# A change to a kernel

A Trainium2 kernel in Tile for eight cores. Each change is traced through the code before it is run; then its result is given, and at the end why.

## The inputs

From the reference program:

~~~python
kernel_name = 'mk_vit_tower_d1_tok_img1024_r4_361add'
~~~

The reference program's inputs, by name, type and shape, before any split over the cores:

~~~text
x: bfloat16 [16, 1, 1024, 256]
L0_tok_W1: bfloat16 [256, 128]
L0_tok_b1: bfloat16 [128]
L0_tok_W2: bfloat16 [128, 1]
L0_tok_b2: bfloat16 [1]
L0_attn_W_k: bfloat16 [256, 256]
L0_attn_W_v: bfloat16 [256, 256]
L0_attn_W_q: bfloat16 [256, 256]
L0_ffn_W1: bfloat16 [8, 1024, 256]
L0_ffn_b1: bfloat16 [8, 1024]
L0_ffn_W2: bfloat16 [8, 256, 1024]
L0_ffn_b2: bfloat16 [8, 256]
~~~

## The kernel

This version passes the check below.

~~~python
import concourse.bass as bass
import concourse.tile as tile
from concourse import mybir
from concourse.libnrt import PhysicalAddress, get_dma_mask_from_physical, logical_to_physical_core_id
from concourse.masks import make_identity
F32 = mybir.dt.float32
BF = mybir.dt.bfloat16
AF = mybir.ActivationFunctionType
OP = mybir.AluOpType
ET = mybir.EngineType
T = 16
D = 256
NH = 16
HW = 1024
def input_shard_spec():
    c = ("core_a", "core_b", "hbm")
    return {
        "x": (None, None, c, None),
        "L0_ffn_W1": (c, None, None),
        "L0_ffn_b1": (c, None),
        "L0_ffn_W2": (c, None, None),
        "L0_ffn_b2": (c, None),
    }
def kernel(tc, ins, outs):
    nc = tc.nc
    x = ins["x"]
    out = outs[0]
    PE, ACT, DVE, POOL = nc.tensor, nc.scalar, nc.vector, nc.gpsimd
    BATCHES = [(0, 2), (2, 4), (4, 6)] + [(u, u + 1) for u in range(6, T)]
    GROUPS = [(u, u + 2) for u in range(0, 8, 2)] + [(u, u + 1) for u in range(8, T)]
    from contextlib import ExitStack
    with ExitStack() as es:
        es.enter_context(nc.allow_low_precision(reason="bf16 state and activations"))
        cp = es.enter_context(tc.sbuf_pool(name="const", bufs=1))
        sp = es.enter_context(tc.sbuf_pool(name="state", bufs=2))
        wp = es.enter_context(tc.sbuf_pool(name="work", bufs=2))
        xs = cp.tile([128, T, D], BF, name="xs")
        xv = x[:, 0, :, :].rearrange("t b d -> b t d")
        wn = cp.tile([128, 3, 2, D], BF, name="wn")
        w1 = cp.tile([128, 8, D], BF, name="w1")
        w2 = cp.tile([128, 2, 1024], BF, name="w2")
        b1 = cp.tile([128, 8], BF, name="b1")
        b2 = cp.tile([128, D], BF, name="b2")
        def ldx(eng, i):
            eng.dma_start(out=xs[:, 4 * i:4 * i + 4, :], in_=xv[:, 4 * i:4 * i + 4, :])
        def ldw(eng, i):
            nm = ("L0_attn_W_k", "L0_attn_W_q", "L0_attn_W_v")[i]
            eng.dma_start(out=wn[:, i], in_=ins[nm][:, :].rearrange("(c p) d -> p c d", p=128))
        ident = cp.tile([128, 128], BF, name="ident")
        nident = cp.tile([128, 128], BF, name="nident")
        eps = cp.tile([128, 1], F32, name="eps")
        sel = cp.tile([128, 128], BF, name="sel")
        mhalf = cp.tile([128, 4], F32, name="mhalf")
        scr = cp.tile([128, 1], F32, name="scr")
        wT = cp.tile([128, 2, 3 * D], BF, name="wT")
        xT = cp.tile([128, 2, T * 128], BF, name="xT")
        cdiag = cp.tile([128, 128], BF, name="cdiag")
        coff = cp.tile([128, 128], BF, name="coff")
        dg = cp.tile([128, T, 128], BF, name="dg")
        ev = cp.tile([128, T], F32, name="ev")
        vr = cp.tile([128, T], F32, name="vr")
        sd = cp.tile([128, T], F32, name="sd")
        wr = cp.tile([128, 2, 3 * D], BF, name="wr")
        qs = cp.tile([128, T, D], BF, name="qs")
        kn = cp.tile([128, T, D], BF, name="kn")
        mr = cp.tile([128, 2 * D], BF, name="mr")
        mg = cp.tile([128, 2 * D], BF, name="mg")
        cg = cp.tile([128, D], BF, name="cg")
        mall = cp.tile([128, 8, 2 * D], BF, name="mall")
        call = cp.tile([128, 8, D], BF, name="call")
        ybuf = cp.tile([128, T, D], BF, name="ybuf")
        recv = [cp.tile([128, 7, t1 - t0, D], BF, name=f"recv{t0}") for (t0, t1) in BATCHES]
        hbuf = cp.tile([128, T, D], BF, name="hbuf")
        st = cp.tile([128, T, 6], F32, name="st")
        mv = cp.tile([128, T, 2], F32, name="mv")
        rs = cp.tile([128, T], F32, name="rs")
        ks = cp.tile([128, T, 32], F32, name="ks")
        st2 = cp.tile([128, T, 6], F32, name="st2")
        mv2 = cp.tile([128, T, 2], F32, name="mv2")
        ve2 = cp.tile([128, T], F32, name="ve2")
        rs2 = cp.tile([128, T], F32, name="rs2")
        w2T = cp.tile([128, 8, D], BF, name="w2T")
        kb = cp.tile([128, T, D], BF, name="kb")
        kr = cp.tile([128, T, 32], BF, name="kr")
        groups = [list(range(8))]
        es.enter_context(tc.manual_schedule(engines={ET.PE, ET.Activation, ET.DVE, ET.Pool}))
        POOL.memset(b2[:], 0.0)
        for i in range(2):
            nc.sync.dma_start(out=xs[:, 2 * i:2 * i + 2, :], in_=xv[:, 2 * i:2 * i + 2, :])
        ldw(nc.scalar, 0)
        ldx(nc.scalar, 1)
        ldw(nc.sync, 2)
        ldw(nc.sync, 1)
        ldx(nc.sync, 2)
        ldx(nc.sync, 3)
        nc.sync.dma_start(out=w2[:], in_=ins["L0_ffn_W2"][0].rearrange("(c p) o -> p c o", p=128))
        nc.sync.dma_start(out=w1[:], in_=ins["L0_ffn_W1"][0].rearrange("(c p) d -> p c d", p=128))
        nc.sync.dma_start(out=b1[:], in_=ins["L0_ffn_b1"][0].rearrange("(c p) -> p c", p=128))
        nc.sync.dma_start(out=b2[0:1, :], in_=ins["L0_ffn_b2"][:, :])
        DVE.memset(eps[:], 1e-5)
        ACT.activation(scr[:], eps[:], AF.Sqrt)
        make_identity(nc, ident[:])
        DVE.tensor_scalar(nident[:], ident[:], -1.0, None, OP.mult)
        POOL.memset(coff[:], -1.0 / D)
        DVE.tensor_tensor(cdiag[:], ident[:], coff[:], OP.add)
        POOL.memset(sel[:], 0.0)
        POOL.memset(sel[0:1, :], 1.0)
        POOL.memset(mhalf[:], -0.5)
        POOL.memset(cg[:], 0.0)
        def rstt(b):
            DVE.scalar_tensor_tensor(ks[:, 4 * b:4 * b + 4, :], sd[:, 4 * b:4 * b + 4].unsqueeze(2).broadcast_to([128, 4, 32]), 1e-6, ks[:, 4 * b:4 * b + 4, :], OP.mult, OP.add)
            DVE.tensor_tensor(ks[:, 4 * b:4 * b + 4, :], ks[:, 4 * b:4 * b + 4, :], sd[:, 4 * b:4 * b + 4].unsqueeze(2).broadcast_to([128, 4, 32]), OP.mult)
        def rstt_pool(b):
            k3 = ks[:, 4 * b:4 * b + 4, :]
            POOL.tensor_tensor(k3, k3, sd[:, 4 * b:4 * b + 4].unsqueeze(2).broadcast_to([128, 4, 32]), OP.mult)
            POOL.tensor_tensor(k3, k3, ev[:, 4 * b:4 * b + 4].unsqueeze(2).broadcast_to([128, 4, 32]), OP.add)
        def rrec(b, t0=0, t1=4):
            DVE.reciprocal(kr[:, 4 * b + t0:4 * b + t1, :].rearrange("p t n -> p (t n)"), ks[:, 4 * b + t0:4 * b + t1, :].rearrange("p t n -> p (t n)"))
        def knmul(b, t0=0, t1=4):
            n = t1 - t0
            DVE.tensor_tensor(
                kn[:, 4 * b + t0:4 * b + t1, :].rearrange("p t (c j n) -> p (t c) j n", c=2, j=8),
                kb[:, 4 * b + t0:4 * b + t1, :].rearrange("p t (c j n) -> p (t c) j n", c=2, j=8),
                kr[:, 4 * b + t0:4 * b + t1, :].rearrange("p t (c n) -> p (t c) n", c=2).unsqueeze(2).broadcast_to([128, 2 * n, 8, NH]),
                OP.mult)
        def diag(t, eng):
            if eng is POOL:
                POOL.tensor_tensor(dg[:, t, :], nident[:], vr[:, t:t + 1].broadcast_to([128, 128]), OP.mult)
            elif eng is ACT:
                ACT.activation(dg[:, t, :], nident[:], AF.Copy, scale=vr[:, t:t + 1])
            else:
                DVE.tensor_scalar(dg[:, t, :], nident[:], vr[:, t:t + 1], None, OP.mult)
        p1 = es.enter_context(tc.psum_pool(name="p1", bufs=1))
        def bank(name):
            return p1.tile([128, 512], F32, name=name)
        rot = {"a": 0, "b": 0}
        ROT = {"a": ("A0", "A1", "z"), "b": ("sqp", "qp", "pt", "dps0")}
        def rbank(r):
            rot[r] += 1
            return bank(ROT[r][(rot[r] - 1) % len(ROT[r])])
        def bfv(t):
            return t[:].bitcast(BF)
        if True:
            POOLSQ = (0, 1, 3, 5)
            ACTSQ = (2,)
            pks = {}
            sqs = {}
            wps = {}
            def wtr(m):
                wps[m] = bfv(rbank("a"))[:, 0:512].rearrange("p (a c b) -> p a c b", a=2, c=2)
                for kc in range(2):
                    for c in range(2):
                        PE.transpose(wps[m][:, kc, c, :], wn[:, m, c, kc * 128:(kc + 1) * 128], ident[:])
            def wcp(m, kc, eng):
                o_ = wr[:, kc, m * D:(m + 1) * D].rearrange("p (c j n) -> p c j n", c=2, j=8)
                i_ = wps[m][:, kc].rearrange("p c (n j) -> p c j n", j=8)
                (ACT.copy if eng is ACT else DVE.tensor_copy)(o_, i_)
            def wcen(m):
                p = rbank("b")[:].rearrange("p (a c) -> p a c", a=2)
                for kc in range(2):
                    for k2 in range(2):
                        PE.matmul(p[:, kc, :], (cdiag if k2 == kc else coff)[:], wr[:, k2, m * D:(m + 1) * D], start=k2 == 0, stop=k2 == 1)
                wps[m] = p
            def wfin(m):
                ACT.copy(wT[:, :, m * D:(m + 1) * D], wps[m])
            def m_trans0(nm, u):
                p = bfv(bank(nm)).rearrange("p (u c h i) -> p u c h i", u=2, c=2, h=2)
                for v in range(2):
                    for c in range(2):
                        for hc in range(2):
                            PE.transpose(p[:, v, c, hc, :], w2[:, hc, (2 * (u + v) + c) * 128:(2 * (u + v) + c + 1) * 128], ident[:])
                wps[10 + u] = p
            def m_tcopy(u, eng=None):
                v = u % 2
                (DVE.tensor_copy if eng is DVE else ACT.copy)(w2T[:, 2 * u:2 * u + 2, :].rearrange("p c (h o) -> p c h o", h=2), wps[10 + u - v][:, v])
            def stats(u):
                for t in (2 * u, 2 * u + 1):
                    DVE.bn_stats(st[:, t, :], xs[:, t, :])
            def aggr(u):
                for t in (2 * u, 2 * u + 1):
                    DVE.bn_aggr(mv[:, t, :], st[:, t, :])
            def vareps(a, b):
                DVE.tensor_scalar(vr[:, a:b], mv[:, a:b, 1], 1e-5, None, OP.add)
            def stdv(a, b):
                ACT.activation(sd[:, a:b], vr[:, a:b], AF.Sqrt)
            pts0 = {}
            def xtr(u):
                pts0[u] = bfv(rbank("a"))[:, 0:512].rearrange("p (a c b) -> p a c b", a=2, c=2)
                for i in range(2):
                    for kc in range(2):
                        PE.transpose(pts0[u][:, i, kc, :], xs[:, 2 * u + i, kc * 128:(kc + 1) * 128], ident[:])
            def xcp(u, eng):
                o_ = xT[:, :, 2 * u * 128:(2 * u + 2) * 128].rearrange("p k (i b) -> p i k b", i=2)
                (ACT.copy if eng is ACT else DVE.tensor_copy)(o_, pts0[u])
            def kproj(u):
                pk = rbank("b")[:].rearrange("p (a c) -> p a c", a=2)
                for i in range(2):
                    t = 2 * u + i
                    for kc in range(2):
                        PE.matmul(pk[:, i, :], xT[:, kc, t * 128:(t + 1) * 128], wT[:, kc, 0:D], start=kc == 0, stop=kc == 1)
                pks[u] = pk
            def kcopy(u):
                ACT.copy(kb[:, 2 * u:2 * u + 2, :], pks[u])
                sqs[u] = hbuf[:, 2 * u:2 * u + 2, :]
                kv = kb[:, 2 * u:2 * u + 2, :]
                if u in ACTSQ:
                    ACT.activation(sqs[u], pks[u], AF.Square)
                else:
                    if u in POOLSQ:
                        POOL.tensor_tensor(sqs[u], kv, kv, OP.mult)
            def dsq(u):
                kv = kb[:, 2 * u:2 * u + 2, :]
                DVE.tensor_tensor(sqs[u], kv, kv, OP.mult)
            kps = {}
            def kred(b):
                kp = rbank("a")[:, 0:128]
                for i in range(2):
                    sv = sqs[2 * b + i].rearrange("p t (c j n) -> p j t c n", c=2, j=8)
                    for j in range(8):
                        PE.matmul(kp[:, i * 64:(i + 1) * 64].rearrange("p (t c n) -> p t c n", t=2, c=2), ident[:], sv[:, j], start=j == 0 and i == 0, stop=j == 7, skip_group_check=True)
                kps[b] = kp
            def ksqrt(b):
                ACT.activation(ks[:, 4 * b:4 * b + 4, :].rearrange("p t n -> p (t n)"), kps[b], AF.Sqrt)
            warm = bank("dps1")
            def fill2(n):
                w = bank("A0")
                for i in range(n):
                    PE.matmul(w[:, 0:128], ident[:], nident[:], start=True, stop=True, skip_group_check=True)
            def fill(n):
                for i in range(n):
                    PE.matmul(warm[:, 0:128], ident[:], nident[:], start=True, stop=True, skip_group_check=True)
            fill(14)
            xtr(0)
            stats(0)
            xcp(0, DVE)
            wtr(0)
            wcp(0, 0, ACT)
            wcp(0, 1, DVE)
            xtr(1)
            fill(2)
            xcp(1, DVE)
            wcen(0)
            wfin(0)
            aggr(0)
            xtr(2)
            xcp(2, DVE)
            wtr(2)
            wcp(2, 0, ACT)
            wcp(2, 1, ACT)
            kproj(0)
            kcopy(0)
            stats(1)
            for u in range(1, 8):
                if u == 4:
                    aggr(2)
                    aggr(3)
                if u == 5:
                    aggr(4)
                    aggr(5)
                    vareps(4, 12)
                    DVE.tensor_scalar(ev[:, 4:12], vr[:, 4:12], 1e-6, None, OP.mult)
                if u + 2 < 8:
                    xtr(u + 2)
                    xcp(u + 2, DVE)
                if u == 2:
                    wtr(1)
                    aggr(1)
                    vareps(0, 4)
                if u == 3:
                    wcen(2)
                    wcp(1, 0, ACT)
                    wcp(1, 1, ACT)
                    stdv(0, 4)
                kproj(u)
                kcopy(u)
                if u == 3:
                    wfin(2)
                    kred(0)
                if u == 4:
                    ksqrt(0)
                    wcen(1)
                    stats(5)
                if u == 5:
                    wfin(1)
                    stdv(4, 12)
                    dsq(4)
                    rstt(0)
                    DVE.reciprocal(rs[:, 0:12], sd[:, 0:12])
                if u <= 3:
                    stats(u + 1)
                if u == 4:
                    for t in (1, 2, 3):
                        diag(t, POOL)
                if u == 6:
                    kred(1)
        S = [None, None]
        Q = {}
        dps = {}
        def bj(ap):
            return ap.rearrange("p (j n) -> p j n", j=8).unsqueeze(2).broadcast_to([128, 8, 8, NH])
        def v4(ap):
            return ap.rearrange("p (j i n) -> p j i n", j=8, i=8)
        def vproj(t):
            for h in range(2):
                if t in VSET[1:]:
                    d = dbank[h][:, (t - VSET[0]) * 128:(t - VSET[0] + 1) * 128]
                else:
                    dbank[h] = bank(f"dps{h}")
                    d = dbank[h][:, 0:128]
                for kc in range(2):
                    PE.matmul(d, xT[:, kc, t * 128:(t + 1) * 128], wT[:, kc, 2 * D + h * 128:2 * D + (h + 1) * 128], start=(kc == 0 and t not in VSET[1:]), stop=(kc == 1 and t == 0), skip_group_check=True)
                dps[t, h] = d
        VSET = (1, 2, 3)
        dbank = {}
        qp = {}
        def qproj(t):
            if t % 2 == 0:
                qp[t // 2] = bank("z" if t == 2 else "qp")
            p = qp[t // 2][:, (t % 2) * D:(t % 2 + 1) * D]
            for kc in range(2):
                PE.matmul(p, xT[:, kc, t * 128:(t + 1) * 128], wT[:, kc, D:2 * D], start=kc == 0, stop=kc == 1)
        def qcopy(t):
            p = qp[t // 2][:, (t % 2) * D:(t % 2 + 1) * D]
            if True:
                ACT.activation(qs[:, t, :], p, AF.Copy, scale=rs[:, t:t + 1])
        sqp = {}
        sls = {}
        def qred(t, h, j0=0, j1=8):
            if h == 0 and j0 == 0:
                sqp[t] = bank("qp" if t in (0, T - 1) else "sqp")[:, 0:D]
            for j in range(j0, j1):
                PE.matmul(sqp[t][:, h * 128:(h + 1) * 128], ident[:], Q[t, h][:, j * 128:(j + 1) * 128], start=(h == 0 and j == 0), stop=j == 7, skip_group_check=True)
        def sqv(t):
            return sqp[t].rearrange("p (c i n) -> p c i n", c=2, i=8)
        def silu_a(t):
            sl = wp.tile([128, D], BF, name="sl")
            ACT.activation(sl[:].rearrange("p (c n i) -> p c i n", c=2, i=8), sqv(t), AF.Silu)
            sls[t] = [sl]
        def silu_b(t, eng=None):
            sc = wp.tile([128, D], BF, name="sc")
            (DVE.tensor_copy if eng is DVE else ACT.copy)(sc[:].rearrange("p (c n i) -> p c i n", c=2, i=8), sqv(t))
            sls[t].append(sc)
        def silu(t):
            silu_a(t)
            silu_b(t)
        os_ = {}
        def post_o(t):
            os_[t] = wp.tile([128, D], BF, name="o")
            DVE.tensor_tensor(os_[t][:], sls[t][0][:], sls[t][1][:], OP.mult)
        def post_h(t):
            DVE.tensor_tensor(hbuf[:, t, :], os_[t][:], xs[:, t, :], OP.add)
        def post_s(t):
            DVE.bn_stats(st2[:, t, :], hbuf[:, t, :])
        def post_a(t):
            DVE.bn_aggr(mv2[:, t, :], st2[:, t, :])
        def group_of(t):
            for (a, b) in GROUPS:
                if a <= t < b:
                    return a, b
        def post_v(t):
            a, b = group_of(t)
            if t == b - 1:
                DVE.tensor_scalar(ve2[:, a:b], mv2[:, a:b, 1], 1e-5, None, OP.add)
                power(a, b)
        def power(a, b):
            POOL.tensor_tensor(rs2[:, a:b], ve2[:, a:b], mhalf[:, 0:b - a], OP.pow)
        def power4(b):
            POOL.tensor_tensor(rs[:, 4 * b:4 * b + 4], vr[:, 4 * b:4 * b + 4], mhalf[:], OP.pow)
        hns = {}
        pts = {}
        hTs = {}
        zs = {}
        def hnorm(t, eng):
            hn = wp.tile([128, 128], BF, name="hn", bufs=4)
            if eng is POOL:
                POOL.tensor_tensor(hn[:], ident[:], rs2[:, t:t + 1].broadcast_to([128, 128]), OP.mult)
            elif eng is DVE:
                DVE.tensor_scalar(hn[:], ident[:], rs2[:, t:t + 1], None, OP.mult)
            else:
                ACT.activation(hn[:], ident[:], AF.Copy, scale=rs2[:, t:t + 1])
            hns[t] = hn
        def htrans(us, nm="pt"):
            pt = bank(nm)[:].rearrange("p (a k b) -> p a k b", a=2, k=2)
            for i, u in enumerate(us):
                for kc in range(2):
                    PE.matmul(pt[:, i, kc, :], hbuf[:, u, kc * 128:(kc + 1) * 128], hns[u][:], start=(i == 0 and kc == 0), stop=True, skip_group_check=True)
            pts[us[0]] = pt
        def hcopy(us, eng=None):
            n = len(us)
            hT = wp.tile([128, 2, 2, 128], BF, name="hT")
            (DVE.tensor_copy if eng is DVE else ACT.copy)(hT[:, 0:n], pts[us[0]][:, 0:n])
            for i, u in enumerate(us):
                hTs[u] = hT[:, i]
        def zpre(us, zb):
            n = len(us)
            PE.matmul(zb[:, 0:n * D], ident[:], hbuf[:, us[0]:us[0] + n, :].rearrange("p t d -> p (t d)"), start=True, stop=False, skip_group_check=True)
            for i, u in enumerate(us):
                PE.matmul(zb[:, i * D:(i + 1) * D], sel[:], call[:, u // 2, :], start=False, stop=False, skip_group_check=True)
        def zpost(u, z):
            for kc in range(2):
                PE.matmul(z, hTs[u][:, kc, :], mall[:, u // 2, kc * D:(kc + 1) * D], start=False, stop=kc == 1, skip_group_check=True)
        def zmm(us, nm="z"):
            zb = bank(nm)
            zpre(us, zb)
            for i, u in enumerate(us):
                zpost(u, zb[:, i * D:(i + 1) * D])
            zs[us[0]] = zb
        def ycopy(us, eng=None):
            n = len(us)
            (DVE.tensor_copy if eng is DVE else ACT.copy)(ybuf[:, us[0]:us[0] + n, :].rearrange("p t d -> p (t d)"), zs[us[0]][:, 0:n * D])
        rts = {}
        hcs = {}
        def rawt(u, nm):
            rts[u] = bfv(bank(nm))[:, 0:256].rearrange("p (k b) -> p k b", k=2)
            for kc in range(2):
                PE.transpose(rts[u][:, kc, :], hbuf[:, u, kc * 128:(kc + 1) * 128], ident[:])
        def rawcopy(u):
            hT = wp.tile([128, 2, 2, 128], BF, name="hT")
            ACT.copy(hT[:, 0], rts[u])
            hTs[u] = hT[:, 0]
        def rawpre(u, nm):
            zs[u] = bank(nm)
            zpre([u], zs[u])
        def rawhc(u):
            hcs[u] = wp.tile([128, D], F32, name="hc")
            ACT.copy(hcs[u][:], zs[u][:, 0:D])
        def rawpost(u):
            zpost(u, zs[u][:, D:2 * D])
        def rawy(u):
            DVE.scalar_tensor_tensor(ybuf[:, u, :], zs[u][:, D:2 * D], rs2[:, u:u + 1], hcs[u][:], OP.mult, OP.add)
        P = {}
        U = {}
        dd = {}
        A = {}
        def mulP(t, h):
            P[h] = wp.tile([128, HW], BF, name=f"P{h}", bufs=1)
            for c in range(2):
                r = slice(c * 512, (c + 1) * 512)
                k = kn[:, t, h * 128 + c * 64:h * 128 + (c + 1) * 64].rearrange("p (j n) -> p j n", j=4).unsqueeze(2).broadcast_to([128, 4, 8, NH])
                DVE.tensor_tensor(P[h][:, r].rearrange("p (j i n) -> p j i n", j=4, i=8), S[h][:, r].rearrange("p (j i n) -> p j i n", j=4, i=8), k, OP.mult)
        def red(t, h):
            for j in range(8):
                PE.matmul(dps[t, h], dg[:, t, :], P[h][:, j * 128:(j + 1) * 128], start=False, stop=j == 7, skip_group_check=True)
        def delta(t, h):
            dd[h] = wp.tile([128, 128], BF, name=f"d{h}")
            if t == 0:
                DVE.tensor_copy(dd[h][:], dps[t, h])
            else:
                ACT.copy(dd[h][:], dps[t, h])
        def mulU(t, h):
            U[h] = wp.tile([128, HW], BF, name=f"U{h}")
            DVE.tensor_tensor(
                v4(U[h][:]), dd[h][:].rearrange("p (i n) -> p i n", i=8).unsqueeze(1).broadcast_to([128, 8, 8, NH]),
                bj(kn[:, t, h * 128:(h + 1) * 128]), OP.mult)
        def addS():
            for c in range(2):
                A[0, c] = bank(f"A{c}")
                PE.matmul(A[0, c][:], ident[:], S[0][:, c * 512:(c + 1) * 512], start=True, stop=False)
        def addU():
            for c in range(2):
                PE.matmul(A[0, c][:], ident[:], U[0][:, c * 512:(c + 1) * 512], start=False, stop=True)
        def addV():
            A[1] = wp.tile([128, HW], BF, name="A1")
            DVE.tensor_tensor(A[1][:], S[1][:], U[1][:], OP.add)
        def tanh(t, h):
            Sn = sp.tile([128, HW], BF, name=f"S{h}", bufs=3)
            if t == 0:
                ACT.activation(Sn[:], U[h][:], AF.Tanh)
            elif h == 0:
                for c in range(2):
                    ACT.activation(Sn[:, c * 512:(c + 1) * 512], A[0, c][:], AF.Tanh)
            else:
                for c in range(2):
                    ACT.activation(Sn[:, c * 512:(c + 1) * 512], A[1][:, c * 512:(c + 1) * 512], AF.Tanh)
            S[h] = Ss[t, h] = Sn
        Ss = {}
        def mulQ(t, h, eng, j0=0, j1=8):
            if (t, h) not in Q:
                Q[t, h] = wp.tile([128, HW], BF, name=f"Q{h}", bufs=3)
            k = qs[:, t, h * 128 + j0 * 16:h * 128 + j1 * 16].rearrange("p (j n) -> p j n", n=NH).unsqueeze(2).broadcast_to([128, j1 - j0, 8, NH])
            r = slice(j0 * 128, j1 * 128)
            eng.tensor_tensor(Q[t, h][:, r].rearrange("p (j i n) -> p j i n", i=8, n=NH), Ss[t, h][:, r].rearrange("p (j i n) -> p j i n", i=8, n=NH), k, OP.mult)
        mp = {}
        def m_mm(hc, cs):
            if hc not in mp:
                mp.setdefault("m", bank("z") if "m" not in mp else mp["m"])
                mp[hc] = mp["m"][:, hc * D:(hc + 1) * D]
            for c in cs:
                PE.matmul(mp[hc], w1[:, c, hc * 128:(hc + 1) * 128], w2T[:, c, :], start=(c == 4 and hc == 0), stop=c == 3, skip_group_check=True)
        def m_copy():
            ACT.copy(mr[:], mp["m"][:])
        def m_cen():
            mp["c"] = bank("z")
            for kc in range(2):
                for k2 in range(2):
                    PE.matmul(mp["c"][:, kc * D:(kc + 1) * D], (cdiag if k2 == kc else coff)[:], mr[:, k2 * D:(k2 + 1) * D], start=k2 == 0, stop=k2 == 1)
        def m_fin():
            ACT.copy(mg[:], mp["c"][:])
        def m_bias(c0, c1):
            if c0 == 0:
                mp["b"] = bank("pt")[:, 0:D]
            for c in range(c0, c1):
                if c < 8:
                    PE.matmul(mp["b"], b1[:, c:c + 1].broadcast_to([128, 128]), w2T[:, c, :], start=c == 0, stop=False)
                else:
                    PE.matmul(mp["b"], sel[:], b2[:], start=False, stop=True)
        def m_bhi():
            ACT.copy(cg[0:1, :], mp["b"][0:1, :])
        with tc.collective(replica_groups=groups, shared_outs=[mall[:], call[:]] + [rv[:] for rv in recv], sems=3 + len(BATCHES)) as cc:
            def m_send(i):
                dst, src = ((mall, mg), (call, cg))[i]
                cc.remote_dma_broadcast_einops(dst[:], src[:], remote_sem=cc.sems[i], repeat="R p f -> S p R f")
                cc.wait_inc(cc.sems[i], 16, acquire=[dst[:]])
            def send(bi):
                t0, t1 = BATCHES[bi]
                sem = cc.sems[2 + bi]
                for arm in tc.SwitchCoreId([ET.Pool, ET.SP], n=256):
                    rank = arm.logical % 8
                    node = arm.node_id_4
                    base = arm.logical - rank
                    phys = [logical_to_physical_core_id(base + r, node) for r in range(8)]
                    if rank != 0:
                        dst = PhysicalAddress.from_phys(phys[0])
                        cc.remote_dma(
                            recv[bi][:, rank - 1], ybuf[:, t0:t1, :], remote_sem=sem,
                            pid=dst.pnc, routing_id=dst.rid, local_sem=cc.sems[2 + len(BATCHES)],
                            dma_engine_mask=get_dma_mask_from_physical(phys[rank], phys[0]))
                        if bi == len(BATCHES) - 1:
                            n = bin(get_dma_mask_from_physical(phys[rank], phys[0])).count("1")
                            cc.wait_inc(
                                cc.sems[2 + len(BATCHES)], n * len(BATCHES), acquire_for_writing=[ybuf[:]],
                                block_collective=True)
                    else:
                        ov = out[t0:t1].rearrange("t b d -> b t d")
                        nc.sync.dma_start(out=ov[0:128], in_=ybuf[:, t0:t1, :])
                        inc = sum(bin(get_dma_mask_from_physical(phys[r], phys[0])).count("1") for r in range(1, 8))
                        cc.wait_inc(sem, inc, acquire=[recv[bi][:]])
                        for t in range(t0, t1):
                            nc.sync.dma_start(out=out[t, 128:].rearrange("(r p) d -> p r d", p=128), in_=recv[bi][:, :, t - t0, :])
            done = [0]
            QDVE = ()
            QSPL = range(9, 14)
            def do_y(us, eng=None):
                ycopy(us, eng)
                sends(us)
            def sends(us):
                for u in us:
                    if u == BATCHES[done[0]][1] - 1:
                        send(done[0])
                        done[0] += 1
            def hstep(u):
                return u + 5 if u <= 7 else u + 4
            def m_all(f, *a):
                return lambda: f(*a)
            PRE_ACT = {
                1: [m_all(qcopy, 1), m_all(qcopy, 2)],
                2: [m_all(m_tcopy, 0)],
                4: [m_all(m_copy)],
                5: [m_all(m_fin)],
            }
            EARLY_ACT = {
                1: [m_all(qcopy, 3), m_all(m_tcopy, 2)],
                2: [m_all(m_tcopy, 3), m_all(m_tcopy, 1)],
                5: [m_all(m_bhi)],
            }
            EARLY_X1 = {
                3: [m_all(m_mm, 0, (6, 7)), m_all(m_mm, 1, (6, 7))],
                5: [m_all(m_cen), m_all(m_bias, 4, 9)],
            }
            EARLY_X2 = {
                2: [m_all(m_mm, 0, (4, 5)), m_all(m_mm, 1, (4, 5))],
                4: [m_all(m_bias, 0, 4)],
            }
            POST_U = {
                2: [m_all(m_mm, 0, (0, 1)), m_all(m_mm, 1, (0, 1))],
                3: [m_all(m_mm, 0, (2, 3)), m_all(m_mm, 1, (2, 3))],
            }
            def stat1(t):
                DVE.bn_stats(st[:, t, :], xs[:, t, :])
            def stat_end():
                for u in (6, 7):
                    aggr(u)
                DVE.tensor_scalar(vr[:, 12:16], mv[:, 12:16, 1], 1e-5, None, OP.add)
            def sd3():
                DVE.tensor_tensor(sd[:, 12:16], vr[:, 12:16], rs[:, 12:16], OP.mult)
            EXTRA = {
                1: [m_all(rrec, 1, 0, 2), m_all(stat1, 12)],
                2: [m_all(rrec, 1, 2, 4), m_all(stat1, 13)],
                3: [m_all(knmul, 1)],
                4: [m_all(stat1, 14), m_all(stat1, 15), m_all(stat_end)],
                5: [m_all(rrec, 2, 0, 2)],
                6: [m_all(rrec, 2, 2, 4), m_all(sd3)],
                7: [m_all(knmul, 2), m_all(rstt, 3)],
                8: [m_all(rrec, 3)],
                9: [m_all(knmul, 3)],
            }
            ADIAG = {4: 11, 7: 12, 8: 13, 9: 14, 10: 15}
            dsq(6)
            vproj(0)
            qproj(0)
            ksqrt(1)
            rrec(0, 0, 1)
            dsq(7)
            rstt_pool(1)
            qcopy(0)
            kred(2)
            kred(3)
            ksqrt(2)
            ksqrt(3)
            qproj(1)
            rrec(0, 1, 4)
            knmul(0, 0, 1)
            rstt_pool(2)
            for t in range(4, 11):
                diag(t, POOL)
            m_trans0("sqp", 0)
            m_trans0("pt", 2)
            for u in VSET:
                vproj(u)
            qproj(2)
            qproj(3)
            for t in range(T):
                last = t == T - 1
                hns_t, hcs_t, zs_t = [[u for u in range(T) if hstep(u) == t - d] for d in (0, 1, 2)]
                if t > 0:
                    mulP(t, 0)
                    red(t, 0)
                if t >= 3:
                    post_s(t - 3)
                if hcs_t:
                    htrans(hcs_t)
                if zs_t:
                    for i, u in enumerate(zs_t):
                        zpost(u, zs[zs_t[0]][:, i * D:(i + 1) * D])
                if 3 <= t and not last:
                    qproj(t + 1)
                for f in EARLY_X1.get(t, ()):
                    f()
                if t > 0:
                    mulP(t, 1)
                    red(t, 1)
                    addS()
                for f in EARLY_X2.get(t, ()):
                    f()
                if t == 0:
                    ACT.activation(scr[:], eps[:], AF.Silu)
                delta(t, 0)
                if t >= 2:
                    silu(t - 2)
                if hcs_t:
                    hcopy(hcs_t)
                for u in hns_t:
                    hnorm(u, ACT)
                for f in PRE_ACT.get(t, ()):
                    f()
                delta(t, 1)
                if zs_t:
                    ycopy(zs_t)
                    if not last:
                        sends(zs_t)
                if 3 <= t and not last:
                    qcopy(t + 1)
                if t - 1 in QSPL:
                    mulQ(t - 1, 1, DVE, 7, 8)
                for f in EXTRA.get(t, ()):
                    f()
                mulU(t, 0)
                if t >= 3:
                    post_a(t - 3)
                if t >= 2:
                    post_o(t - 2)
                if t >= 3:
                    post_v(t - 3)
                if last:
                    sends(zs_t)
                    hnorm(12, POOL)
                    mulQ(14, 1, POOL, 0, 4)
                    mulQ(14, 1, DVE, 4, 8)
                mulU(t, 1)
                if t >= 2:
                    post_h(t - 2)
                if t > 0:
                    addU()
                    addV()
                if t == 0:
                    knmul(0, 1, 4)
                for f in POST_U.get(t, ()):
                    f()
                for f in EARLY_ACT.get(t, ()):
                    f()
                if t in ADIAG:
                    diag(ADIAG[t], ACT)
                tanh(t, 0)
                if last:
                    zmm(hcs_t)
                    ycopy(hcs_t)
                    htrans([11, 12])
                    pts[12] = pts[11][:, 1:2]
                    hcopy([11])
                tanh(t, 1)
                if t in (5, 6):
                    m_send(t - 5)
                if t == 4:
                    power4(3)
                if not last:
                    mulQ(t, 0, POOL)
                    if t in QSPL:
                        mulQ(t, 1, POOL, 0, 7)
                    elif t not in QDVE and t != 14:
                        mulQ(t, 1, POOL)
                if t + 1 < T and t + 1 not in VSET:
                    vproj(t + 1)
                if t == 0:
                    pass
                if 1 <= t and not last:
                    qred(t - 1, 0)
                    qred(t - 1, 1)
                if hcs_t and not last:
                    zs[hcs_t[0]] = bank("z")
                    zpre(hcs_t, zs[hcs_t[0]])
            def post_o_direct(t):
                os_[t] = wp.tile([128, D], BF, name="o")
                DVE.tensor_tensor(
                    os_[t][:].rearrange("p (c n i) -> p c i n", c=2, i=8),
                    sls[t][0][:].rearrange("p (c n i) -> p c i n", c=2, i=8), sqv(t), OP.mult)
            qred(14, 0)
            mulQ(15, 0, DVE, 0, 4)
            mulQ(15, 0, POOL, 4, 8)
            sends([10])
            zs[11] = bank("dps0")
            zpre([11], zs[11])
            zpost(11, zs[11][:, 0:D])
            qred(14, 1)
            post_s(13)
            hcopy([12], DVE)
            post_a(13)
            ycopy([11])
            silu_a(14)
            mulQ(15, 1, DVE, 0, 4)
            post_v(13)
            mulQ(15, 1, DVE, 4, 8)
            sends([11])
            zs[12] = bank("dps1")
            zpre([12], zs[12])
            zpost(12, zs[12][:, 0:D])
            rawt(13, "A1")
            do_y([12])
            rawcopy(13)
            qred(15, 0)
            qred(15, 1)
            rawpre(13, "A0")
            rawpost(13)
            post_o_direct(14)
            post_h(14)
            rawt(14, "pt")
            rawpre(14, "z")
            post_s(14)
            silu_a(15)
            rawhc(13)
            rawcopy(14)
            rawpost(14)
            rawhc(14)
            post_a(14)
            post_v(14)
            post_o_direct(15)
            rawy(13)
            sends([13])
            post_h(15)
            rawt(15, "A1")
            rawpre(15, "dps0")
            post_s(15)
            rawcopy(15)
            rawpost(15)
            rawhc(15)
            post_a(15)
            post_v(15)
            rawy(14)
            sends([14])
            rawy(15)
            sends([15])
~~~

## The check

Each version is built for the chip and then run in the instruction-level simulator with its race detector on. The run must end, and the outputs must be finite and agree with the reference within bounds. A version can fail by a data race, a semaphore race, a deadlock, NaN or inf, wrong values, a read of memory that it has not written, or a refusal by the build. The simulator fills memory that was never written with NaN and refuses most reads of bytes that still belong to an earlier tile. Tile gives a tile its slot at its first write; tiles of one tag take their slots in the order in which the code first writes them, while other ready work may be reordered; a deadlock over slots is found when the kernel is built. The race detector takes semaphore waits and drains, with what follows from them, as order. Queue order serves between TensorE's matmuls and transposes, except in the row-tile case below; on another engine it does not order a compute instruction's write after an earlier compute instruction's read, whatever the distance. It also counts as data races, when nothing orders them, two engines on one PSUM bank and 32-partition quadrant, reads included; two matmuls from different row tiles of one tiling mode into one bank and quadrant; and two Pool instructions in which different Q7 cores both read or both write the same 16 partitions, the cores being counted from each operand's start partition. A wait on an engine's compute instruction covers its earlier compute instructions. Most reads of SBUF or PSUM bytes last written under another tensor's name are refused, padding included.

## Change 1, to the kernel above

~~~diff
--- before.py
+++ after.py
@@ -555,25 +555,25 @@
             PRE_ACT = {
                 1: [m_all(qcopy, 1), m_all(qcopy, 2)],
                 2: [m_all(m_tcopy, 0)],
-                4: [m_all(m_copy)],
-                5: [m_all(m_fin)],
             }
             EARLY_ACT = {
                 1: [m_all(qcopy, 3), m_all(m_tcopy, 2)],
                 2: [m_all(m_tcopy, 3), m_all(m_tcopy, 1)],
+                4: [m_all(m_fin)],
                 5: [m_all(m_bhi)],
             }
             EARLY_X1 = {
                 3: [m_all(m_mm, 0, (6, 7)), m_all(m_mm, 1, (6, 7))],
-                5: [m_all(m_cen), m_all(m_bias, 4, 9)],
+                5: [m_all(m_bias, 7, 9)],
             }
             EARLY_X2 = {
                 2: [m_all(m_mm, 0, (4, 5)), m_all(m_mm, 1, (4, 5))],
-                4: [m_all(m_bias, 0, 4)],
+                4: [m_all(m_copy), m_all(m_bias, 0, 3), m_all(m_cen)],
             }
             POST_U = {
                 2: [m_all(m_mm, 0, (0, 1)), m_all(m_mm, 1, (0, 1))],
                 3: [m_all(m_mm, 0, (2, 3)), m_all(m_mm, 1, (2, 3))],
+                4: [m_all(m_bias, 3, 7)],
             }
             def stat1(t):
                 DVE.bn_stats(st[:, t, :], xs[:, t, :])
@@ -698,8 +698,8 @@
                     pts[12] = pts[11][:, 1:2]
                     hcopy([11])
                 tanh(t, 1)
-                if t in (5, 6):
-                    m_send(t - 5)
+                if t in (4, 5):
+                    m_send(t - 4)
                 if t == 4:
                     power4(3)
                 if not last:
~~~

### Trace

1. The diff, hunk by hunk.
- PRE_ACT loses `m_copy` at trip 4 (bank z to `mr`) and `m_fin` at trip 5 (bank z to `mg`).
- EARLY_ACT gains `m_fin` at trip 4.
- EARLY_X1 at trip 5 drops `m_cen`, and its bias range goes from (4, 9) to (7, 9) (bank pt).
- EARLY_X2 at trip 4 becomes `m_copy`, `m_bias(0, 3)`, `m_cen` (banks z, pt, z).
- POST_U gains `m_bias(3, 7)` at trip 4 (bank pt).
- `m_send(0)` and `m_send(1)` move from trips 5 and 6 to trips 4 and 5 (`mall`, `call`, `cc.sems[0]`, `cc.sems[1]`).

2. Is the product in `mp["m"]` complete when `m_copy` reads it? The `m_mm` calls run with chunks 4, 5 (trip 2, EARLY_X2), 0, 1 (trip 2, POST_U), 6, 7 (trip 3, EARLY_X1) and 2, 3 (trip 3, POST_U). The start flag falls on `c == 4 and hc == 0` and the last chunk is 3. All eight chunks precede trip 4, and `m_copy` still reads `mp["m"][:]` in full.

3. Bank z has one slot. From `qproj(2)` on, its order is `qproj(2)` and `qproj(3)`, drained by `qcopy(2)` and `qcopy(3)` in trip 1; then `mp["m"]`; then `mp["c"]`. In the new trip 4 list `m_copy` stands before `m_cen`, so the old tile's last reader is written before the new tile's first write. `m_cen` reads `mr`, which that `m_copy` wrote under that name. The following user is `bank("z")` for `zpre`: `hstep(0)` is 5, so `hcs_t` is first non-empty at trip 6. `m_fin` reads `mp["c"]` in trip 4, two trips before it.

4. Does the earlier `m_cen` form a cycle between TensorE and ScalarE? TensorE in trip 4 runs `red(4,0)`, `qproj(5)`, `red(4,1)`, `addS`, bias chunks 0 to 2, `m_cen`, then `addU`, chunks 3 to 6, `vproj(5)` and `qred(3)`. ScalarE runs `m_copy`, `delta(4,0)`, `silu(2)`, `delta(4,1)`, `qcopy(5)`, `m_fin`, `diag(11)`, `tanh(4,0)`, `tanh(4,1)`. `m_copy` needs only trip 3 matmuls. The deltas need the two `red` calls, which stand ahead of `m_cen` on TensorE. `silu(2)` needs `qred(2)` from trip 3. `m_fin` needs `m_cen`, which needs `m_copy`. Each edge points backwards in the listing, so no loop arises.

5. Bias ranges: 0 to 2, 3 to 6, then 7 and 8. Nine calls, each once; `c0 == 0` allocates pt once, chunk 0 carries start and chunk 8 carries stop. Chunk 8 uses `sel` and `b2`, as wide as before. The `w2T` chunks come from `m_tcopy` of 2 (trip 1), 0, 3 and 1 (trip 2), so all are written by trip 4.

6. Could another start flag clear pt between these pieces? The Trainium skill's PSUM page says that a first matmul clears written bits over its own 2 KiB bank and the quadrants it writes. Between the pieces TensorE writes the dps, A0, A1, z, qp and sqp banks, none of them pt. The earlier pt tile from `m_trans0("pt", 2)` was read by `m_tcopy` in trips 1 and 2. `htrans` takes pt first at trip 6, after `m_bhi` in trip 5. The open group stays intact.

7. Is `mg` ready when `m_send(0)` reads it at trip 4? `m_fin` is listed in EARLY_ACT of trip 4 and the send follows `tanh(4,1)`. The tracked write of `mg[:]` precedes the DMA read, and `mg` is never written again. For `m_send(1)`, `m_bhi` writes row 0 of `cg` in EARLY_ACT of trip 5, after chunk 8 in EARLY_X1 of the same trip; the rest of `cg` was zeroed by Pool at the start.

8. Semaphores: each index is used once, with its own `wait_inc(..., 16, acquire=[dst[:]])`. The order 0 then 1 stays, and the `send` semaphores begin at 2. `sends` first acts after `ycopy` at trip 7, so no order against them flips. Every core issues its own broadcast before waiting on it, in the same order, so an earlier wait cannot close a ring between cores. If Pool holds the wait, `mulQ(4)` is delayed, yet nothing before the send depends on `mulQ(4)`.

9. Readers of the results: `call` at the end of trip 6 in `zpre`, `mall` at trip 7 in `zpost`. Both acquisitions now occur sooner, in trips 4 and 5. `power4(3)` after the send still reads `vr[:, 12:16]` from `stat_end` in trip 4's EXTRA, and its first consumer `sd3` is in trip 6.

10. Weighing: the riskiest new access is `m_cen` taking bank z within the trip that drains it; the position of `m_copy` ahead of `m_cen` in the list closes that. No fault was found in counts, slots or waits, so a pass is the forecast.

Verdict before the run: it passes the check (chance of passing: 93 in 100).

### Result

The version passed the check.

## Why change 1 passed

A near version deadlocked:

~~~text
concourse.bass_interp.DeadlockException: Deadlock detected!
Tile z_822 (needed by I-823, InstMatmult from kernel.py::496) is waiting for a slot of tag 'z' (without tag= or offset=, a tile's tag is its name) of pool 'p1' (bufs=1); all of that tag's slots are held by z_636.
If the tiles on a line above must be live at the same time, raise bufs= for their tag or give some of them another tag.
Core 0, ins I-824, InstMatmult from kernel.py::496 deadlocked waiting for instruction I-823, InstMatmult from kernel.py::496 to start in instruction I-824
[cut]
~~~

From that version to this one:

~~~diff
--- before.py
+++ after.py
@@ -556,5 +556,4 @@
                 1: [m_all(qcopy, 1), m_all(qcopy, 2)],
                 2: [m_all(m_tcopy, 0)],
-                4: [m_all(m_copy)],
             }
             EARLY_ACT = {
@@ -570,5 +569,5 @@
             EARLY_X2 = {
                 2: [m_all(m_mm, 0, (4, 5)), m_all(m_mm, 1, (4, 5))],
-                4: [m_all(m_bias, 0, 3), m_all(m_cen)],
+                4: [m_all(m_copy), m_all(m_bias, 0, 3), m_all(m_cen)],
             }
             POST_U = {
~~~

Bank z is the weak place. Pool `p1` has `bufs=1`, so `mp["c"] = bank("z")` in `m_cen` gets its slot once the last reader of `mp["m"]` is done. That reader is `m_copy`, `ACT.copy(mr[:], mp["m"][:])`. It also writes the `mr` that `m_cen` reads. The passing version lists `m_copy` before `m_cen` in `EARLY_X2[4]`: write `mr`, free z, then multiply.

The near version kept `m_copy` in `PRE_ACT[4]`, which runs after `EARLY_X2[4]`. There `m_cen` came first in code order. Its z tile (z_822, needed by I-823) waited for a slot held by z_636, likely `mp["m"]`. The release of z_636 needed `m_copy`, which stands later and likely had to wait for `m_cen`'s earlier reads of `mr`. That closes the cycle. The message names the slot and its holder; the `mr` edge is read from the code.

The rule is that a one-slot tag must see its old tile's last reader ahead of the new tile's first write if that reader has to wait for the instruction making that write or for work behind it. It comes from the message and the check's text on slots. The rest holds: the nine bias matmuls keep one start and one stop in bank pt, and `m_fin` and `m_bhi` precede their sends. The deadlock was found in the build, so nothing reached a chip.

The trace in hindsight. The forecast was right. Step 3 decided it, naming both the freed z slot and the `mr` write; step 10 ranked it as the riskiest access.

Step 4, "needs only trip 3 matmuls", is false: the product's chunks 4, 5, 0, 1 run in trip 2 and 6, 7, 2, 3 in trip 3. Step 5's "Nine calls" is right only of the matmuls: three calls of `m_bias` issue 3 + 4 + 2 = 9 of them. Step 8, "first acts after `ycopy` at trip 7", is false: batch (0, 2) needs u = 1, and `hstep(1)` = 6, so the first send is in trip 8.

Step 8's "If Pool holds the wait" was a guess; `cc.wait_inc` by default holds no engine. Step 9, "Both acquisitions now occur sooner", is false for the same reason: only the declarations moved to trips 4 and 5, and the waits stay with the reads of `call` in trip 6 and of `mall` in trip 7. The pass settles, for the simulator, the earlier sends and the bias split.

To carry over. When a matmul stage moves earlier within a trip, check that the copy producing its operand and draining its one-slot PSUM tag still comes before it in the order the code emits, not merely in the same trip.
